# A change to a kernel

A Trainium2 kernel in raw Bass. Each change is traced through the code before it is run; then its result is given, and at the end why.

## The inputs

From the reference program:

~~~python
kernel_name = 'mk_prb_d1_jaxref_r8_49c55d'
_drawn_inputs = setup_inputs
def setup_inputs(seed: int=0):
    np.random.seed(seed)
    _w = jnp.asarray
    def _L0_attn_setup():
        import jax, jax.numpy as jnp
        import numpy as np
        D_MODEL = 256
        HEADS = 16
        HEAD_DIM = D_MODEL // HEADS
        key = jax.random.key(seed)
        k1, k2, k3 = jax.random.split(key, 3)
        B, S = (1, 256)
        x = jax.random.normal(k1, (B, S, D_MODEL), dtype=jnp.float32)
        Wqkv_w = jax.random.normal(k2, (D_MODEL + 2 * HEAD_DIM, D_MODEL), dtype=jnp.float32) * D_MODEL ** (-0.5)
        Wqkv_b = jnp.zeros((D_MODEL + 2 * HEAD_DIM,), dtype=jnp.float32)
        out_w = jax.random.normal(k3, (D_MODEL, D_MODEL), dtype=jnp.float32) * D_MODEL ** (-0.5)
        out_b = jnp.zeros((D_MODEL,), dtype=jnp.float32)
        return {'x': x, 'Wqkv_w': Wqkv_w, 'Wqkv_b': Wqkv_b, 'out_w': out_w, 'out_b': out_b}
    _L0_attn_in = _L0_attn_setup()
    def _L0_ffn_setup():
        import jax, jax.numpy as jnp
        import numpy as np
        D_MODEL = 256
        FFN_HIDDEN = 256
        N_EXPERTS = 16
        TOP_K = 4
        key = jax.random.key(seed)
        k1, k2, k3, k4, k5 = jax.random.split(key, 5)
        scale = 1.0 / np.sqrt(D_MODEL)
        x = jax.random.normal(k1, (2, 512, D_MODEL), dtype=jnp.float32)
        w_router = jax.random.normal(k2, (N_EXPERTS, D_MODEL), dtype=jnp.float32) * scale
        w_gate = jax.random.normal(k3, (N_EXPERTS, D_MODEL, FFN_HIDDEN), dtype=jnp.float32) * scale
        w_up = jax.random.normal(k4, (N_EXPERTS, D_MODEL, FFN_HIDDEN), dtype=jnp.float32) * scale
        w_down = jax.random.normal(k5, (N_EXPERTS, FFN_HIDDEN, D_MODEL), dtype=jnp.float32) * (1.0 / np.sqrt(FFN_HIDDEN))
        return {'x': x, 'w_router': w_router, 'w_gate': w_gate, 'w_up': w_up, 'w_down': w_down}
    _L0_ffn_in = _L0_ffn_setup()
    _d = {'L0_attn_x': _L0_attn_in['x'], 'L0_attn_Wqkv_w': _L0_attn_in['Wqkv_w'], 'L0_attn_Wqkv_b': _L0_attn_in['Wqkv_b'], 'L0_attn_out_w': _L0_attn_in['out_w'], 'L0_attn_out_b': _L0_attn_in['out_b'], 'L0_ffn_w_router': _L0_ffn_in['w_router'], 'L0_ffn_w_gate': _L0_ffn_in['w_gate'], 'L0_ffn_w_up': _L0_ffn_in['w_up'], 'L0_ffn_w_down': _L0_ffn_in['w_down']}
    _x0 = _d['L0_attn_x']
    _d['L0_attn_x'] = jax.random.normal(jax.random.fold_in(jax.random.key(seed), 1), (8, 256, 256), dtype=_x0.dtype)
    del _x0
    return _d
def setup_inputs(seed=0):
    import zlib
    import numpy as np
    out = dict(_drawn_inputs(seed))
    spreads = {'L0_attn_Wqkv_b': (0.0, 0.1), 'L0_attn_out_b': (0.0, 0.1)}
    factors = {}
    for name, (base, spread) in spreads.items():
        noise = np.random.default_rng([zlib.crc32(name.encode()), seed]).standard_normal(out[name].shape)
        drawn = base * np.exp(spread * noise) if base else spread * noise
        out[name] = jnp.asarray(drawn.astype(out[name].dtype))
    for name, factor in factors.items():
        out[name] = (out[name] * factor).astype(out[name].dtype)
    return out
~~~

## The kernel

This version passes the check below. Parts that the changes do not touch are left out, as marked.

~~~python
from contextlib import ExitStack
import concourse.bass as bass
from concourse import mybir
ALU = mybir.AluOpType
ACT = mybir.ActivationFunctionType
AX = mybir.AxisListType
F32 = mybir.dt.float32
F32R = mybir.dt.float32r
BF16 = mybir.dt.bfloat16
I32 = mybir.dt.int32
U32 = mybir.dt.uint32
P = 128
# ... lines 13 to 17 left out
        self.eng, self.sem, self.n = eng, sem, 0
# ... lines 19 to 22 left out
def attention_and_experts(nc, x, wqkv, bqkv, wout, bout, wrouter, wgate, wup, wdown, out):
    B, S, D = x.shape
    E, _, F = wgate.shape
    T = B * S
    NT = T // P
    HD = (wqkv.shape[0] - D) // 2
    H = D // HD
    KC = D // P
    FC = F // P
    GT = 4
    NG = NT // GT
    GW = GT * P
    HALF = S // 2
    NU = 4
    QC = 32
    NB = 12
    NHP = H // NU
    RING = 4
    KBUF = 3
    MT = (T * TOP_K + E * (P - 1)) // P
    TURNS, REST = MT // RING, MT % RING
    NOROW = T
    assert (D, S, F, HD, E, KC, FC) == (2 * P, 2 * P, 2 * P, 16, 16, 2, 2) and T & (T - 1) == 0
# ... lines 46 to 49 left out
    xn_d = nc.dram_tensor("xn_d", (T, D), F32).ap()
    q_d = nc.dram_tensor("q_d", (2 * B, 2, KC, P, HALF), F32).ap()
    k_d = nc.dram_tensor("k_d", (2, HD, T), F32).ap()
    slots_d = nc.dram_tensor("slots_d", (P * MT, 2), I32).ap()
    odd_d = nc.dram_tensor("odd_d", (T, D), F32).ap()
    with ExitStack() as ctx:
        def sb(name, shape, dt=F32):
            return ctx.enter_context(nc.sbuf_tensor(name, shape, dt))
# ... lines 58 to 67 stand in the diff
        pt = sb("pt", [P, 2, NU, H * QC])
        ct = sb("ct", [P, 2, NHP, P])
        out_buf = sb("out_buf", [P, 4 * D])
# ... lines 71 to 77 stand in the diff
        ident = sb("ident", [P, P])
        ident_b = sb("ident_b", [P, P], BF16)
        below = sb("below", [P, P], BF16)
        ones_b = sb("ones_b", [P, P], BF16)
        from_q = sb("from_q", [P, QC])
        after_q = sb("after_q", [P, NU, P])
        wqT = sb("wqT", [P, KC, D])
        wvrkT = sb("wvrkT", [P, KC, 48])
        woT = sb("woT", [P, KC, D])
# ... lines 87 to 89 left out
        bo = sb("bo", [P, D])
# ... lines 91 to 95 left out
        logits = sb("logits", [P, NT, E])
        probs = sb("probs", [P, NT, E])
# ... lines 98 to 101 left out
        iota_e = sb("iota_e", [P, E])
        onehot = out_buf[:].rearrange("p (t k e) -> p t k e", t=NT, k=TOP_K)
        chosen = sb("chosen", [P, NT, E], BF16)
        PADT = NT // 2
        scan_t = sb("scan_t", [P, 2, PADT + NT, E])
        PADE = E // 2
        scan_e = sb("scan_e", [P, 2, PADE + E])
        ntile_i = sb("ntile_i", [P, E], I32)
        first_row = sb("first_row", [P, E])
# ... lines 111 to 113 left out
        slot_pf = sb("slot_pf", [P, NT, TOP_K])
        row_coef = sb("row_coef", [P, NT, TOP_K, 2], I32)
        tile_no = sb("tile_no", [1, MT])
        tile_ge = scan_t[0:1].rearrange("p a t e -> p (a t e)").bitcast(BF16)[:, 0:MT * E].rearrange("p (j e) -> p j e", j=MT)
        tile_ef = sb("tile_ef", [1, MT])
        tile_e = sb("tile_e", [1, MT], I32)
        slots = sb("slots", [P, MT + RING, 2], I32)
        get_row = sb("get_row", [P, MT + RING], I32)
# ... lines 122 to 130 stand in the diff
                found.append(region[:, at:at + n])
                at += n
            assert at <= WORK
            return found
        v_xn, v_xnT, v_qhl, v_khl, v_vr, v_wo = carve(
            early, [2 * GT * D, 2 * KC * GW, 2 * KC * GW, 2 * GW, GW, KC * D])
        xn = v_xn.rearrange("p (b u d) -> p b u d", b=2, u=GT)
        xnT = v_xnT.rearrange("p (b c t) -> p b c t", b=2, c=KC)
        qhl = v_qhl.bitcast(F32R).rearrange("p (a m t) -> p a m t", a=2, m=KC)
        khl = v_khl.bitcast(F32R).rearrange("p (a t) -> p a t", a=2)
        vr = v_vr
        v_wn, = carve(early, [KC * D + D], at=2 * GT * D + 2 * KC * GW)
# ... lines 143 to 149 stand in the diff
        sg = v_s.rearrange("p (b f) -> p b f", b=2)
        hh = v_h.rearrange("p (b f) -> p b f", b=2)
        hT = v_hT.rearrange("p (b c t) -> p b c t", b=2, c=FC)
        ys = v_y.rearrange("p (r d) -> p r d", r=RING)
        x_in = [sem(f"x_in{g}") for g in range(NG)]
        w_in = sem("w_in")
        b_in = sem("b_in")
        wo_in = sem("wo_in")
# ... lines 158 to 169 left out
        xn_stored = [sem(f"xn_stored{b}") for b in range(2)]
# ... lines 171 to 181 left out
        vrT_ps = sem("vrT_ps")
# ... lines 183 to 185 left out
        shifted = sem("shifted")
        exped = sem("exped")
        chosen_ready = sem("chosen_ready")
        place_ps = sem("place_ps")
        route_ready = sem("route_ready")
        tile_e_ready = sem("tile_e_ready")
        list_init = sem("list_init")
        init_stored = sem("init_stored")
# ... lines 194 to 200 stand in the diff
        max_done = sem("max_done")
        max_joined = sem("max_joined")
# ... lines 203 to 209 stand in the diff
        ct_ready = sem("ct_ready")
        c_ps = sem("c_ps")
        rden_ready = sem("rden_ready")
        ctx_ready = sem("ctx_ready")
        t_ps = sem("t_ps")
        cxt_ready = sem("cxt_ready")
        o_ps = sem("o_ps")
        o_added = sem("o_added")
        gathered = [sem(f"gathered{r}") for r in range(RING)]
        y_sent = [sem(f"y_sent{r}") for r in range(RING)]
# ... lines 220 to 234 left out
        N_EXP = 3 * B
        block = ctx.enter_context(nc.Block())
        def ctx_bank(b, qt):
            return 0 if (b, qt) == (B - 1, 1) else 6
        def out_bank(b, qt):
            return 1 if (b, qt) == (B - 1, 1) else 7
        def tiles_on(r):
            return TURNS + (r < REST)
        def block_of(n):
            half, kt, u = ((0, 0), (1, 0), (1, 1))[n // NU] + (n % NU,)
            return half, u, (NU + 1 + u if kt else NU if half else u)
        @block.sync
        def _(sp):
            def load_x(g):
                sp.dma_start(xs[:, g * GT:(g + 1) * GT, :],
# ... lines 250 to 254 left out
            sp.dma_start(wq_nat, wqkv[0:D, :].rearrange("(m p) d -> p m d", p=P)).then_inc(w_in, 16)
            sp.dma_start(wvrk_nat[0:16, :], wqkv[D + HD:D + 2 * HD, :]).then_inc(w_in, 16)
            sp.dma_start(wvrk_nat[16:32, :], wrouter).then_inc(w_in, 16)
            sp.dma_start(wvrk_nat[32:48, :], wqkv[D:D + HD, :]).then_inc(w_in, 16)
            load_x(1)
            for m in range(KC):
                sp.dma_start(bq[:, m:m + 1], bqkv[m * P:(m + 1) * P].rearrange("(h d a) -> d h a", d=HD, a=1),
                             allow_slow_non_contiguous=True).then_inc(b_in, 16)
            sp.wait_ge(consts, 1)
            sp.dma_start(bvrk[0:16, :], column(bqkv[D + HD:D + 2 * HD])).then_inc(b_in, 16)
            sp.dma_start(bvrk[32:48, :], column(bqkv[D:D + HD])).then_inc(b_in, 16)
            sp.dma_start(wo_nat, wout.rearrange("(m p) d -> p m d", p=P)).then_inc(wo_in, 16)
            load_x(2)
            load_x(3)
            sp.dma_start(bo[:, :], bout.partition_broadcast(P)).then_inc(bo_in, 16)
            def load_k(start, stop):
                sp.wait_ge(k_stored, 32 * (stop // GW))
                for r in range(4):
                    sp.dma_start(k_all[16 * r:16 * r + 16, start:stop].bitcast(F32), k_d[r // 2, :, start:stop]
# ... lines 274 to 282 stand in the diff
            def store_xn(g):
                sp.wait_ge(xn_ready, GT * (g + 1))
                sp.dma_start(xn_d[g * GW:(g + 1) * GW, :].rearrange("(u p) d -> p u d", p=P), xn[:, g % 2]
                             ).then_inc(xn_stored[g % 2], 16)
            zeros = scan_t[:, 0].rearrange("p t e -> p (t e)")[:, 0:D]
            sp.dma_start(odd_d.rearrange("(u p) d -> p u d", p=P), zeros.unsqueeze(1).to_broadcast([P, NT, D])
                         ).then_inc(odd_zeroed, 16)
            store_xn(0)
            for g in range(NG):
                cols = slice(g * GW, (g + 1) * GW)
                sp.wait_ge(kl_ready, g + 1)
                for a in range(2):
# ... lines 295 to 304 stand in the diff
                sp.wait_ge(ql_ready, KC * (g + 1))
                for a in range(2):
                    for m in range(KC):
                        sp.dma_start(q_d[4 * g:4 * g + 4, a, m].rearrange("b p t -> p b t"),
                                     qhl[:, a, m].rearrange("p (b t) -> p b t", b=4).bitcast(F32)).then_inc(q_stored, 16)
                if g == 1:
                    load_k(0, GW)
# ... lines 312 to 333 stand in the diff
                         slots_d.rearrange("(p j) a -> p (j a)", p=P)).then_inc(list_in, 16)
            for start, stop in ((0, (B - 1) * S), ((B - 1) * S, T)):
                sp.wait_ge(o_added, 2 * (stop // S))
                sp.dma_start(out_rows[start:stop, :].rearrange("(u p) d -> p u d", p=P),
                             xs[:, start // P:stop // P, :]).then_inc(base_stored, 16)
            sp.wait_ge(base_stored, 32)
            sp.wait_ge(merged, 16)
        @block.gpsimd
        def _(pool):
# ... lines 343 to 345 left out
            for t in (ident, ident_b):
                const(pool.memset(t[:, :], 0.0))
            for t in (ident, ident_b):
                const(pool.affine_select(out=t[:, :], in_=t[:, :], compare_op=ALU.not_equal, fill=1.0, base=0,
                                   pattern=[[-1, P]], channel_multiplier=1))
            const(pool.memset(from_q[:], 1.0))
            const(pool.memset(after_q[:], 0.0))
            const(pool.memset(below[:], 1.0))
            const(pool.affine_select(out=from_q[:], in_=from_q[:], compare_op=ALU.is_ge, fill=0.0, base=-64,
                               pattern=[[-1, QC]], channel_multiplier=1))
            const(pool.affine_select(out=after_q[:], in_=after_q[:], compare_op=ALU.not_equal, fill=MASKED, base=63,
                               pattern=[[-QC, NU], [1, P]], channel_multiplier=-1))
# ... lines 358 to 364 left out
            const(pool.iota(iota_e[:], [[1, E]], base=0, channel_multiplier=0,
                      allow_small_or_imprecise_dtypes=True))
            const(pool.iota(row_coef[:, :, :, 0], [[P, NT], [0, TOP_K]], base=0, channel_multiplier=1))
            const(pool.iota(tile_no[:], [[1, MT]], base=0, channel_multiplier=0,
                      allow_small_or_imprecise_dtypes=True))
            pool.iota(slots[:], [[0, MT + RING], [-NOROW, 2]], base=NOROW, channel_multiplier=0
                      ).then_inc(list_init, 1)
            const(pool.affine_select(out=after_q[:], in_=after_q[:], compare_op=ALU.is_ge, fill=MASKED, base=95 * P * P + QC,
                               pattern=[[QC, NU], [-1, P]], channel_multiplier=-P * P))
            for r in range(KBUF):
                const(pool.tensor_copy(ks[64:96, r, 0:NU], after_q[64:96]))
# ... lines 376 to 381 stand in the diff
                for t in range(GT * g, GT * (g + 1)):
                    pool.tensor_tensor(xs[:, t, :], xs[:, t, :], bo[:, :], ALU.add).then_inc(xb_ready, 1)
            for g in range(NG):
                add_bias(g)
            def copy_k(b):
                pool.wait_ge(k_all_in, 64 if b < 2 else 128)
                if b >= KBUF:
                    pool.wait_ge(s_ps, (b - KBUF + 1) * NB)
                for at, n, kt in ((0, NU + 1, 0), (NU + 1, NU, 1)):
# ... lines 391 to 415 stand in the diff
                b = 2 + t // 3
                if t % 3 == 0 and KBUF <= b < B:
                    copy_k(b)
                    pool.wait_ge(k_ready, 2 * b + 2)
                for k in range(TOP_K):
                    pool.indirect_dma_start(
                        slots_d, bass.IndirectOffsetOnAxis(ap=slot_i[:, t, k:k + 1], axis=0),
                        row_coef[:, t, k, :], None, bounds_check=last_slot, oob_is_err=False,
# ... lines 424 to 426 left out
            pool.wait_ge(s_ps, NB * (B - 1))
            def gather(j):
                if j >= RING:
                    pool.wait_ge(xgT_ps, j - RING + 1)
                pool.indirect_dma_start(
                    xg[:, j % RING, :], None, xn_d, bass.IndirectOffsetOnAxis(ap=get_row[:, j:j + 1], axis=0),
                    bounds_check=last_row, oob_is_err=False).then_inc(gathered[j % RING], 16)
            def send(j):
# ... lines 435 to 437 left out
                elif j == 1:
                    pool.wait_ge(odd_zeroed, 16)
                else:
                    pool.wait_ge(y_sent[(j - 2) % RING], 16 * ((j - 2) // RING + 1))
                pool.indirect_dma_start(
                    odd_d if j % 2 else out_rows, bass.IndirectOffsetOnAxis(ap=slots[:, j, 0:1], axis=0), ys[:, j % RING, :], None,
                    bounds_check=last_row, oob_is_err=False, compute_op=ALU.add).then_inc(y_sent[j % RING], 16)
            AHEAD = RING - 1
# ... lines 446 to 455 left out
            for r in range(RING):
# ... lines 457 to 464 left out
        def _(pe):
            pe.wait_ge(masks, 4)
            pe.wait_ge(w_in, 16 * N_W)
            for c in range(KC):
                for m in range(KC):
                    last = pe.transpose(bank[:, 6, c * D + m * P:c * D + (m + 1) * P],
                                        wq_nat[:, m, c * P:(c + 1) * P], ident[:, :])
            last.then_inc(w_ps, 1)
            for c in range(KC):
                last = pe.transpose(bank[:, 5, c * 48:(c + 1) * 48], wvrk_nat[0:48, c * P:(c + 1) * P],
                                    ident[0:48, 0:48])
            last.then_inc(w_ps, 1)
            def transpose_x(g):
# ... lines 478 to 480 left out
                for u in range(GT):
                    pe.wait_ge(xn_ready, GT * g + u + 1)
                    for c in range(KC):
                        t = pe.transpose(bank[:, XT_BANK[g % 2] + c, u * P:(u + 1) * P], xn[:, g % 2, u, c * P:(c + 1) * P],
                                         ident[:, :])
                        if u == GT - 1:
                            t.then_inc(xT_ps, 1)
            def project(g):
# ... lines 489 to 498 left out
                if 0 < g < NG - 1:
# ... lines 500 to 509 left out
            for c in range(KC):
                for m in range(KC):
                    last = pe.transpose(bank[:, 7, c * D + m * P:c * D + (m + 1) * P],
                                        wo_nat[:, m, c * P:(c + 1) * P], ident[:, :])
            last.then_inc(w_ps, 1)
            pe.wait_ge(w_act, 2)
            for g in range(NG):
                project(g)
                if g == 0:
                    transpose_x(1)
                pe.wait_ge(vr_ready, g + 1)
                if g:
                    pe.wait_ge(vl_ready, g)
                for u in range(GT):
                    t = pe.transpose(bank[:, 5, u * 32:(u + 1) * 32], vr[0:32, u * P:(u + 1) * P],
                                     ident[0:32, 0:32])
# ... lines 526 to 539 stand in the diff
                pe.matmul(bank[:, N % 3, :], k, q, start=True, stop=True).then_inc(p1_ps, 1)
# ... lines 541 to 552 stand in the diff
                pe.matmul(bank[:, 3 + N % 2, :], k, q, start=True, stop=True).then_inc(s_ps, 1)
            def weigh_v(b, g):
                G = 3 * b + g
                half, kt = ((0, 0), (1, 0), (1, 1))[g]
                pe.wait_ge(exp_done, NU * (G + 1))
                if kt == 0 and 2 * b + half:
                    pe.wait_ge(ct_ready, 2 * b + half)
                weights = pt[:, G % 2].rearrange("p u (h j q) -> p j h u q", h=NHP, j=4)
# ... lines 561 to 564 left out
            def context(b, qt):
                pe.wait_ge(ct_ready, 2 * b + qt + 1)
                if (b, qt) == (0, 0):
                    pe.wait_ge(route_ready, 1)
                else:
                    pe.wait_ge(ctx_ready, 2 * b + qt)
                for h in range(NHP):
                    t = pe.transpose(bank[:, ctx_bank(b, qt), h * P:(h + 1) * P], ct[:, qt, h, :], ident[:, :])
# ... lines 573 to 582 stand in the diff
            def project_out(b, qt):
                pe.wait_ge(cxt_ready, 2 * b + qt + 1)
                for c in range(KC):
# ... lines 586 to 597 stand in the diff
                            weigh_v(b - 1, 2)
                            transpose_context(b - 1, 0)
# ... lines 600 to 617 stand in the diff
                pe.wait_ge(chosen_ready, len(CHOICE_PARTS))
                flat = chosen[:].rearrange("p t e -> p (t e)")
                pe.matmul(bank[:, 6, 0:NT * E], below[:, :], flat, start=True, stop=True)
                pe.matmul(bank[:, 6, NT * E:2 * NT * E], ones_b[:, :], flat, start=True, stop=True).then_inc(place_ps, 1)
            pe.wait_ge(masks, 19 + 4 * KBUF)
            pe.wait_ge(vl_ready, NG)
            pe.wait_ge(ql_ready, KC * NG)
            for n in range(NB):
# ... lines 626 to 632 stand in the diff
            project_out(B - 1, 0)
            pe.wait_ge(experts_in, 16 * N_EXP)
            pe.wait_ge(tile_e_ready, 1)
            def tile_xT(j, r, came):
                pe.wait_ge(gathered[r], came)
                for c in range(KC):
                    t = pe.transpose(bank[:, 7, c * P:(c + 1) * P], xg[:, r, c * P:(c + 1) * P], ident[:, :])
                t.then_inc(xgT_ps, 1)
            def expert(j):
                return pe.value_load(tile_e[0:1, bass.ds(j, 1)], min_val=0, max_val=E - 1)
            def tile_gate_up(j, buf, e):
                pe.wait_ge(xgT_ready, j + 1)
                for c in range(KC):
                    mm = pe.matmul(bank[:, 2 + buf, :], xT[:, buf, c, :],
                                   wgu[:, bass.ds(e * KC + c, 1), :], start=(c == 0), stop=(c == KC - 1))
                mm.then_inc(gu_ps, 1)
            def tile_hT(j, buf):
                pe.wait_ge(h_ready, j + 1)
                for c in range(FC):
                    t = pe.transpose(bank[:, 6, c * P:(c + 1) * P], hh[:, buf, c * P:(c + 1) * P], ident[:, :])
                t.then_inc(hT_ps, 1)
            def tile_down(j, buf, e):
                pe.wait_ge(hT_ready, j + 1)
                for c in range(FC):
                    mm = pe.matmul(bank[:, 4 + buf, 0:D], hT[:, buf, c, :],
                                   wdn[:, bass.ds(e * FC + c, 1), :], start=(c == 0), stop=(c == FC - 1))
                mm.then_inc(dn_ps, 1)
            def tiles(base, turn, first, n=RING):
                es = {}
                for u in range(n):
# ... lines 663 to 667 left out
                    if not (n == REST and u == n - 1):
                        tile_xT(j + 1, (u + 1) % RING, turn * 16 + (32 if u == RING - 1 else 16))
# ... lines 670 to 675 left out
            def last_output(u):
                if u == 0:
                    context(B - 1, 1)
                if u == 1:
                    transpose_context(B - 1, 1)
                if u == 2:
                    project_out(B - 1, 1)
            weigh_v(B - 1, 2)
            pe.wait_ge(o_added, 2 * B - 1)
            tile_xT(0, 0, 16)
            tiles(0, 0, True)
            with pe.Fori(1, TURNS) as i:
                tiles(i * RING, i, False)
            tiles(TURNS * RING, TURNS, False, REST)
# ... lines 690 to 696 left out
        def _(act):
# ... lines 698 to 725 left out
            for g in range(NG):
                act.wait_ge(proj_ps, 3 * g + 1)
                if g:
                    act.wait_ge(vrT_ps, g)
# ... lines 730 to 735 left out
                if 0 < g < NG - 1:
# ... lines 737 to 755 left out
                act.wait_ge(vrT_ps, g + 1)
                vl = bank[:, 5, 0:GT * 32].rearrange("p (u c) -> p u c", u=GT)
                act.activation(v_all[:, g * GT:(g + 1) * GT, 0:HD], vl[:, :, 0:HD], ACT.Copy)
                act.activation(logits[:, g * GT:(g + 1) * GT, :], vl[:, :, HD:HD + E], ACT.Copy
                               ).then_inc(vl_ready, 1)
            exp_logits(2)
            def exp_scores(b, n):
                N = b * NB + n
                G = N // NU
                act.wait_ge(s_ps, N + 1)
                if n % NU == 0 and G >= 2:
                    act.wait_ge(pv_ps, G - 1)
                act.activation(pt[:, G % 2, n % NU, :], bank[:, 3 + N % 2, :], ACT.Exp).then_inc(exp_done, 1)
            def keep_context(b, qt):
                act.wait_ge(pv_ps, 3 * b + 2 * qt + 1)
                if b:
                    act.wait_ge(c_ps, 2 * b + qt - 1)
                act.activation(ct[:, qt].rearrange("p h t -> p (h t)"), bank[:, 5, :], ACT.Copy).then_inc(ct_ready, 1)
            def keep_cxt(b, qt):
                act.wait_ge(t_ps, 2 * b + qt + 1)
                act.activation(cxt[:, qt].rearrange("p c t -> p (c t)"), bank[:, out_bank(b, qt), 0:D], ACT.Copy
                               ).then_inc(cxt_ready, 1)
# ... lines 778 to 798 stand in the diff
            for b in range(B):
                batch(b)
            keep_cxt(B - 1, 0)
            def tile_silu(j, buf):
                act.wait_ge(gu_ps, j + 1)
                act.activation(sg[:, buf, :], bank[:, 2 + buf, 0:F], ACT.Silu).then_inc(silu_ready, 1)
            def tile_xT(j, buf):
                act.wait_ge(xgT_ps, j + 1)
                act.activation(xT[:, buf].rearrange("p c t -> p (c t)"), bank[:, 7, 0:D], ACT.Copy
                               ).then_inc(xgT_ready, 1)
            def tile_y(j, r, sent):
# ... lines 810 to 812 left out
                act.activation(ys[:, r, :], bank[:, 4 + r % 2, 0:D], ACT.Copy).then_inc(y_ready, 1)
            def tiles(base, turn, first, n=RING):
                for u in range(n):
# ... lines 816 to 819 left out
                    if first and u == 1:
                        keep_cxt(B - 1, 1)
                    if u < 2 and not first:
                        tile_y(j - 2, u + 2, None if isinstance(turn, int) and turn == 1 else turn * 16 - 16)
                    elif u >= 2:
                        tile_y(j - 2, u - 2, None if first else turn * 16)
            keep_context(B - 1, 1)
            tile_xT(0, 0)
            tiles(0, 0, True)
            tiles(RING, 1, False)
            with act.Fori(2, TURNS) as i:
                tiles(i * RING, i, False)
            tiles(TURNS * RING, TURNS, False, REST)
            for j in (MT - 2, MT - 1):
                tile_y(j, j % RING, 16 * (j // RING))
        @block.vector
        def _(dve):
            ln = Steps(dve, dve_ln)
            def normalise(g):
# ... lines 839 to 853 left out
                if g >= 2:
                    dve.wait_ge(xT_ps, 2 * (g - 1))
                    dve.wait_ge(xn_stored[g % 2], 16 * (g // 2))
# ... lines 857 to 871 left out
            def choose(part):
                start, stop = CHOICE_PARTS[part]
                ts = slice(start * GT, stop * GT)
                def spread(ap, n):
                    return ap.unsqueeze(2).to_broadcast([P, (stop - start) * GT, n])
                dve.wait_ge(vl_ready, stop)
                rt(dve.tensor_reduce(rowstat[:, ts], logits[:, ts], AX.X, ALU.max))
                dve.tensor_tensor(logits[:, ts], logits[:, ts], spread(rowstat[:, ts], E), ALU.subtract
# ... lines 880 to 883 left out
                rt(dve.tensor_tensor(probs[:, ts], probs[:, ts], spread(rowstat[:, ts], E), ALU.mult))
# ... lines 885 to 897 left out
                rt(dve.tensor_tensor(choice[:, start * GT * TOP_K:stop * GT * TOP_K],
                                     top_ef[:, ts].rearrange("p t k -> p (t k)").unsqueeze(2).to_broadcast([P, n, E]),
                                     iota_e[:].unsqueeze(1).to_broadcast([P, n, E]), ALU.is_equal))
# ... lines 901 to 903 left out
            for g in range(NG):
# ... lines 905 to 923 left out
            scanned_e = scan_e[:, (E.bit_length() - 1) % 2]
# ... lines 925 to 927 left out
            def sum_over_tiles():
                dve.wait_ge(place_ps, 1)
                dve.wait_ge(odd_zeroed, 16)
                rt(dve.tensor_copy(probs[:].rearrange("p t e -> p (t e)"), bank[:, 6, 0:NT * E]))
                rt(dve.tensor_copy(scan_t[:, 0, PADT:, :], bank[:, 6, NT * E:2 * NT * E].rearrange("p (t e) -> p t e", t=NT)))
# ... lines 933 to 937 left out
            def first_rows():
# ... lines 939 to 943 left out
                while step < E:
                    rt(dve.tensor_tensor(scan_e[:, 1 - esrc, PADE:], scan_e[:, esrc, PADE:],
                                         scan_e[:, esrc, PADE - step:PADE + E - step], ALU.add))
# ... lines 947 to 949 left out
            def choice_slots():
                rt(dve.tensor_tensor(probs[:], probs[:], before, ALU.add))
                rt(dve.tensor_tensor(probs[:], probs[:], first_row[:].unsqueeze(1).to_broadcast([P, NT, E]),
# ... lines 953 to 966 left out
            def tile_experts():
                rt(dve.tensor_tensor(tile_ge, tile_no[:].unsqueeze(2).to_broadcast([1, MT, E]),
                                     end[0:1].unsqueeze(1).to_broadcast([1, MT, E]), ALU.is_ge))
                rt(dve.tensor_reduce(tile_ef[:], tile_ge, AX.X, ALU.add))
                dve.tensor_scalar(tile_e[:], tile_ef[:], float(E - 1), None, ALU.min).then_inc(tile_e_ready, 1)
            mx = Steps(dve, dve_mx)
            def row_max(b, n):
# ... lines 974 to 989 stand in the diff
                dve.tensor_tensor(nm[:, 1, :], nm_f[:, :], nm[:, 0, :].bitcast(F32), ALU.subtract).then_inc(nm_ready, 1)
            def normalise_context(b, qt):
                dve.wait_ge(c_ps, b * 2 + (qt + 1))
                c = bank[:, ctx_bank(b, qt), :].rearrange("p (h v) -> p h v", h=H)
                dve.reciprocal(rden[:, qt, :], c[:, :, HD]).then_inc(rden_ready, 1)
                dve.wait_ge(rden_ready, b * 2 + (qt + 1))
                dve.tensor_tensor(ctx_n[:, qt].rearrange("p (h v) -> p h v", h=H), c[:, :, 0:HD],
                                  rden[:, qt, :].unsqueeze(2).to_broadcast([P, H, HD]), ALU.mult
                                  ).then_inc(ctx_ready, 1)
            def add_out(b, qt):
                dve.wait_ge(o_ps, b * 2 + (qt + 1))
# ... lines 1001 to 1030 stand in the diff
            slot_numbers()
            dve.wait_ge(xb_ready, NT)
            for b in range(B):
                if b == B - 1:
                    tile_experts()
                batch(b)
            add_out(B - 1, 0)
            def tile_h(j, buf):
                dve.wait_ge(silu_ready, j + 1)
                dve.scalar_tensor_tensor(out=hh[:, buf, :], in0=sg[:, buf, :],
                                         scalar=slots[:, bass.ds(j, 1), 1].bitcast(F32),
                                         in1=bank[:, 2 + buf, F:2 * F], op0=ALU.mult, op1=ALU.mult
                                         ).then_inc(h_ready, 1)
            def tile_hT(j, buf):
                dve.wait_ge(hT_ps, j + 1)
                dve.tensor_copy(hT[:, buf].rearrange("p c t -> p (c t)"), bank[:, 6, 0:F]).then_inc(hT_ready, 1)
            def tiles(base, first, n=RING):
                for u in range(n):
                    tile_h(base + u, u % 2)
                    if first:
                        if u == 0:
                            normalise_context(B - 1, 1)
                        if u == 2:
                            add_out(B - 1, 1)
# ... lines 1055 to 1057 left out
            with dve.Fori(1, TURNS) as i:
                tiles(i * RING, False)
            tiles(TURNS * RING, False, REST)
# ... lines 1061 to 1081 left out
~~~

## The check

Each version is built for the chip and then run in the instruction-level simulator with its race detector on. The run must end, and the outputs must be finite and agree with the reference within bounds. A version can fail by a data race, a semaphore race, a deadlock, NaN or inf, wrong values, a read of memory that it has not written, or a refusal by the build. The simulator fills memory that was never written with NaN and refuses most reads of bytes that still belong to an earlier tile. The race detector takes semaphore waits and drains, with what follows from them, as order. Queue order serves between TensorE's matmuls and transposes, except in the row-tile case below; on another engine it does not order a compute instruction's write after an earlier compute instruction's read, whatever the distance. It also counts as data races, when nothing orders them, two engines on one PSUM bank and 32-partition quadrant, reads included; two matmuls from different row tiles of one tiling mode into one bank and quadrant; and two Pool instructions in which different Q7 cores both read or both write the same 16 partitions, the cores being counted from each operand's start partition. A wait on an engine's compute instruction covers its earlier compute instructions. Most reads of SBUF or PSUM bytes last written under another tensor's name are refused, padding included.

## Change 1, to the kernel above

~~~diff
--- before.py
+++ after.py
@@ -58,10 +58,13 @@
         def sem(name):
             return ctx.enter_context(nc.semaphore(name))
         bank = ctx.enter_context(nc.psum_tensor("bank", [P, 8, 512], F32))
+        with nc.sbuf_tensor("wgu_low", [P, (E - 4) * KC, 2 * F], F32) as wgu_low:
+            with nc.sbuf_tensor("qs_wgu", [P, 2, H, HALF], F32R) as qs_wgu:
+                pass
         wgu = sb("wgu", [P, E * KC, 2 * F])
         wdn = sb("wdn", [P, E * FC, D])
         xs = sb("xs", [P, NT, D])
-        k_all = wgu[0:64, (E - 2) * KC:, :].rearrange("p r f -> p (r f)").bitcast(F32R)
+        k_all = wdn[0:64, (E - 4) * FC:, :].rearrange("p r f -> p (r f)").bitcast(F32R)
         KV = 2 * NU + 1
         ks = sb("ks", [P, KBUF, KV, P], F32R)
         v_all = sb("v_all", [P, NT, VW])
@@ -71,7 +74,7 @@
         ctx_n = out_buf[:, 0:2 * D].rearrange("p (a d) -> p a d", a=2)
         cxt = out_buf[:, 2 * D:].rearrange("p (a c t) -> p a c t", a=2, c=KC)
         rden = sb("rden", [P, 2, H])
-        pmax = sb("pmax", [P, 2, H, NU])
+        pmax = sb("pmax", [P, 2, 2, H, NU])
         pmax1 = sb("pmax1", [P, H, NU])
         nm_f = sb("nm_f", [P, QC])
         nm = sb("nm", [P, 2, QC], F32R)
@@ -122,9 +125,10 @@
         WORK = 32 * 256
         with nc.sbuf_tensor("early", [P, WORK], F32) as early:
             pass
-        with nc.sbuf_tensor("qs", [P, 2, 2, H, HALF], F32R) as qs:
+        with nc.sbuf_tensor("qs_late", [P, 2, 2, H, HALF], F32R) as qs_late:
             pass
         late = sb("late", [P, WORK])
+        qs = [qs_wgu[:], qs_late[:, 0], qs_late[:, 1]]
         def carve(region, spans, at=0):
             found = []
             for n in spans:
@@ -143,7 +147,7 @@
         wq_nat = v_wn[:, 0:KC * D].rearrange("p (m d) -> p m d", m=KC)
         wvrk_nat = v_wn[:, KC * D:KC * D + D]
         wo_nat = v_wo.rearrange("p (m d) -> p m d", m=KC)
-        v_xg, v_xT, v_s, v_h, v_hT, v_y = carve(late, [RING * D, 2 * D, 2 * F, 2 * F, 2 * F, RING * D])
+        v_xg, v_xT, v_s, v_h, v_hT, v_y = carve(late, [RING * D, 2 * D, 2 * F, 2 * F, 2 * F, RING * D], at=WORK // 2)
         assert (2 * RING * D + 2 * D + 6 * F) * 2 <= WORK
         xg = v_xg.rearrange("p (r d) -> p r d", r=RING)
         xT = v_xT.rearrange("p (b c t) -> p b c t", b=2, c=KC)
@@ -194,7 +198,7 @@
         scattered = [sem(f"scattered{b}") for b in range(2)]
         list_in = sem("list_in")
         rows_ready = sem("rows_ready")
-        q_in = [[sem(f"q_in{b}{h}") for h in range(2)] for b in range(2)]
+        q_in = [[sem(f"q_in{b}{h}") for h in range(2)] for b in range(3)]
         k_ready = sem("k_ready")
         qs_padded = sem("qs_padded")
         p1_ps = sem("p1_ps")
@@ -203,7 +207,7 @@
         dve_mx = sem("dve_mx")
         nm_ps = sem("nm_ps")
         nm_ready = sem("nm_ready")
-        m_in = [sem(f"m_in{b}") for b in range(2)]
+        m_in = [sem(f"m_in{b}") for b in range(3)]
         s_ps = sem("s_ps")
         exp_done = sem("exp_done")
         pv_ps = sem("pv_ps")
@@ -274,9 +278,9 @@
                                  ).then_inc(k_all_in, 16)
             def load_q(b, half):
                 for r in range(4):
-                    sp.dma_start(qs[16 * r:16 * r + 16, b % 2, half].rearrange("p (m h) t -> p m (h t)", m=KC).bitcast(F32),
+                    sp.dma_start(qs[b % 3][16 * r:16 * r + 16, half].rearrange("p (m h) t -> p m (h t)", m=KC).bitcast(F32),
                                  q_d[2 * b + half, r % 2].rearrange("m (d h) t -> d m (h t)", d=HD)
-                                 ).then_inc(q_in[b % 2][half], 16)
+                                 ).then_inc(q_in[b % 3][half], 16)
             sp.wait_ge(list_init, 1)
             sp.dma_start(slots_d.rearrange("(p j) a -> p (j a)", p=P),
                          slots[:, 0:MT, :].rearrange("p j a -> p (j a)")).then_inc(init_stored, 16)
@@ -295,10 +299,7 @@
                     sp.dma_start(k_d[a, :, cols], khl[32:48, a, :].bitcast(F32)).then_inc(k_stored, 16)
                 if g < NG - 1:
                     store_xn(g + 1)
-                else:
-                    for r in range(2):
-                        sp.wait_ge(xn_stored[r], 16 * NG // 2)
-                    sp.wait_ge(vrT_ps, NG)
+                if g == 2:
                     sp.wait_ge(q_stored, 64)
                     for half in range(2):
                         load_q(0, half)
@@ -312,22 +313,25 @@
             def load_m(b):
                 sp.wait_ge(nm_ready, b + 1)
                 for a in range(2):
-                    sp.dma_start(qs[96 + a:97 + a, b % 2].rearrange("o e h t -> o (e h t)").bitcast(F32),
-                                 nm[:, a, :].bitcast(F32)).then_inc(m_in[b % 2], 16)
+                    sp.dma_start(qs[b % 3][96 + a:97 + a].rearrange("o e h t -> o (e h t)").bitcast(F32),
+                                 nm[:, a, :].bitcast(F32)).then_inc(m_in[b % 3], 16)
             load_k(GW, T)
+            for r in range(2):
+                sp.wait_ge(xn_stored[r], 16 * NG // 2)
+            sp.wait_ge(vrT_ps, NG)
+            for half in range(2):
+                load_q(1, half)
             sp.wait_ge(q_stored, 64 * NG)
             sp.wait_ge(w_ps, 3)
+            load_m(0)
             for half in range(2):
-                load_q(1, half)
-            load_m(0)
+                load_q(2, half)
             for b in range(B - 1):
-                if b < B - 2:
-                    sp.wait_ge(s_ps, b * NB + NU)
-                    load_q(b + 2, 0)
                 load_m(b + 1)
-                if b < B - 2:
-                    sp.wait_ge(s_ps, b * NB + NB)
-                    load_q(b + 2, 1)
+                if b + 3 < B:
+                    sp.wait_ge(s_ps, (b + 1) * NB)
+                    for half in range(2):
+                        load_q(b + 3, half)
             for b in range(2):
                 sp.wait_ge(scattered[b], 16 * TOP_K * NT // 2)
             sp.dma_start(slots[:, 0:MT, :].rearrange("p j a -> p (j a)"),
@@ -376,6 +380,12 @@
                 const(pool.tensor_copy(ks[64:96, r, NU + 1:], after_q[64:96]))
                 const(pool.memset(ks[64:96, r, NU].bitcast(F32), 0.0))
                 const(pool.memset(ks[96:128, r].bitcast(F32), 1.0))
+            def from_rows(buf):
+                for half in range(2):
+                    pool.tensor_copy(qs[buf][64:96, half].rearrange("p h (u q) -> p (h u) q", q=QC),
+                                     from_q[64:96].unsqueeze(1).to_broadcast([32, H * NU, QC])).then_inc(qs_padded, 1)
+            from_rows(0)
+            pool.wait_ge(qs_padded, 2)
             def add_bias(g):
                 pool.wait_ge(bo_in, 16)
                 pool.wait_ge(xn_ready, GT * (g + 1))
@@ -391,25 +401,21 @@
                     keys = k_all[:, b * S + kt * P:b * S + (kt + 1) * P]
                     pool.tensor_copy(ks[0:64, b % KBUF, at:at + n], keys.unsqueeze(1).to_broadcast([64, n, P])
                                      ).then_inc(k_ready, 1)
-            def from_rows(buf):
-                for half in range(2):
-                    pool.tensor_copy(qs[64:96, buf, half].rearrange("p h (u q) -> p (h u) q", q=QC),
-                                     from_q[64:96].unsqueeze(1).to_broadcast([32, H * NU, QC])).then_inc(qs_padded, 1)
+            copy_k(0)
+            copy_k(1)
             pool.wait_ge(vrT_ps, NG)
             for r in range(2):
                 pool.wait_ge(xn_stored[r], 16 * NG // 2)
             pool.wait_ge(xb_ready, NT)
-            copy_k(0)
-            from_rows(0)
-            copy_k(1)
+            from_rows(1)
             pool.wait_ge(w_ps, 3)
             pool.wait_ge(q_stored, 64 * NG)
             pool.wait_ge(k_stored, 32 * NG)
-            from_rows(1)
+            from_rows(2)
             copy_k(2)
             pool.wait_ge(init_stored, 16)
             last_slot = pool.to_reg(P * MT - 1)
-            pool.wait_ge(qs_padded, 4)
+            pool.wait_ge(qs_padded, 6)
             pool.wait_ge(k_ready, 6)
             pool.wait_ge(route_ready, 1)
             for t in range(NT):
@@ -526,14 +532,14 @@
                 t.then_inc(vrT_ps, 1)
             def queries(b, n, rows):
                 half, u, kv = block_of(n)
-                return ks[0:rows, b % KBUF, kv, :], qs[0:rows, b % 2, half, :, u * QC:(u + 1) * QC]
+                return ks[0:rows, b % KBUF, kv, :], qs[b % 3][0:rows, half, :, u * QC:(u + 1) * QC]
             def scores_for_max(b, n):
                 N = b * NB + n
                 if n == 0:
                     pe.wait_ge(k_ready, 2 * b + 2)
                 if n % NU == 0 and n < 2 * NU:
-                    pe.wait_ge(q_in[b % 2][n // NU], 64 * (b // 2 + 1))
-                    pe.wait_ge(qs_padded, 2 * (b % 2) + n // NU + 1)
+                    pe.wait_ge(q_in[b % 3][n // NU], 64 * (b // 3 + 1))
+                    pe.wait_ge(qs_padded, 2 * (b % 3) + n // NU + 1)
                 if N >= 3:
                     pe.wait_ge(max_done, N - 2)
                 k, q = queries(b, n, 96)
@@ -541,12 +547,12 @@
             def transpose_max(b):
                 pe.wait_ge(max_joined, b + 1)
                 if b >= 2:
-                    pe.wait_ge(o_added, 2 * b - 2)
-                pe.transpose(bank[:, 7, 0:P], pmax[:].rearrange("p a h u -> p (a h u)"), ident[:, :]).then_inc(nm_ps, 1)
+                    pe.wait_ge(o_added, 2 * b - 3)
+                pe.transpose(bank[:, 7, 0:P], pmax[:, b % 2].rearrange("p a h u -> p (a h u)"), ident[:, :]).then_inc(nm_ps, 1)
             def scores(b, n):
                 N = b * NB + n
                 if n == 0:
-                    pe.wait_ge(m_in[b % 2], 32 * (b // 2 + 1))
+                    pe.wait_ge(m_in[b % 3], 32 * (b // 3 + 1))
                 if N >= 2:
                     pe.wait_ge(exp_done, N - 1)
                 k, q = queries(b, n, 98)
@@ -573,10 +579,9 @@
                 t.then_inc(c_ps, 1)
             def transpose_context(b, qt):
                 pe.wait_ge(ctx_ready, 2 * b + qt + 1)
-                if qt == 0:
-                    pe.wait_ge(nm_ready, min(b + 2, B))
-                elif (b, qt) != (B - 1, 1):
-                    pe.wait_ge(o_added, 2 * b + 1)
+                if (b, qt) != (B - 1, 1):
+                    pe.wait_ge(nm_ready, min(b + 2 + qt, B))
+                    pe.wait_ge(o_added, 2 * b + qt)
                 for c in range(KC):
                     t = pe.transpose(bank[:, out_bank(b, qt), c * P:(c + 1) * P], ctx_n[:, qt, c * P:(c + 1) * P], ident[:, :])
                 t.then_inc(t_ps, 1)
@@ -586,12 +591,15 @@
                     mm = pe.matmul(bank[:, out_bank(b, qt), D:2 * D], cxt[:, qt, c, :], woT[:, c, :], start=(c == 0),
                                    stop=(c == KC - 1))
                 mm.then_inc(o_ps, 1)
-            LATE_START = {0: (0,), 1: (1,), 2: (2,), 7: (3, 4), 8: (5, 6), 9: (7, 8), 10: (9, 10), 11: (11,)}
+            AHEAD_MAX = NB + NB // 2
+            LATE_START = {0: (6,), 1: (7,), 2: (8,), 6: (9,), 7: (10,), 8: (11,), 9: (12, 13), 10: (14, 15), 11: (16, 17)}
+            def ahead(b, s):
+                for n in [NB + n for n in LATE_START.get(s, ())] if b == 0 else [b * NB + s + AHEAD_MAX]:
+                    if n < B * NB:
+                        scores_for_max(n // NB, n % NB)
             def batch(b):
                 for s in range(NB):
-                    if b < B - 1:
-                        for n in LATE_START.get(s, ()) if b == 0 else (s,):
-                            scores_for_max(b + 1, n)
+                    ahead(b, s)
                     scores(b, s)
                     if b:
                         if s == 1:
@@ -600,18 +608,18 @@
                         if s == 3:
                             context(b - 1, 1)
                             project_out(b - 1, 0)
-                        if s == 7:
+                        if s == 9:
                             transpose_context(b - 1, 1)
-                        if s == 9:
+                        if s == 11:
                             project_out(b - 1, 1)
                     if s == 5:
                         weigh_v(b, 0)
+                    if s == (7 if b else 8) and b < B - 1:
+                        transpose_max(b + 1)
                     if s == 8:
                         context(b, 0)
                     if s == 9:
                         weigh_v(b, 1)
-                if b < B - 1:
-                    transpose_max(b + 1)
             def count_choices():
                 pe.wait_ge(masks, 11)
                 pe.wait_ge(xT_act, 2 * NG - 1)
@@ -626,7 +634,10 @@
                 scores_for_max(0, n)
                 if n == 2:
                     count_choices()
-            transpose_max(0)
+            for n in range(NB // 2):
+                scores_for_max(1, n)
+                if n == 1:
+                    transpose_max(0)
             for b in range(B):
                 batch(b)
             transpose_context(B - 1, 0)
@@ -778,21 +789,28 @@
             def load_experts(b, which):
                 src = (wgate, wup, wdown)[which][bass.ds(b * (E // B), E // B)].rearrange("e (c p) f -> p (e c) f", p=P)
                 rows = bass.ds(b * (E // B * KC), E // B * KC)
-                if b == B - 1 and which == 0:
-                    act.wait_ge(k_ready, 2 * B)
+                if b >= B - 2:
+                    if which == 2:
+                        act.wait_ge(k_ready, 2 * B)
+                    else:
+                        act.wait_ge(s_ps, NB * (B - 1))
                 dst = wdn[:, rows, :] if which == 2 else wgu[:, rows, which * F:(which + 1) * F]
                 act.dma_start(dst, src).then_inc(experts_in, 16)
             def batch(b):
                 for s in range(NB):
                     exp_scores(b, s)
-                    if s in (3, 5, 7):
+                    if b < B - 2 and s in (3, 5, 7):
                         load_experts(b, s // 2 - 1)
+                    if b == B - 2 and s in (3, 5):
+                        load_experts(B - 2 + s // 5, 2)
+                    if b == B - 1 and s < 4:
+                        load_experts(B - 2 + s // 2, s % 2)
                     if b:
                         if s == 1:
                             keep_cxt(b - 1, 0)
                         if s == 2:
                             keep_context(b - 1, 1)
-                        if s == 8:
+                        if s == 10:
                             keep_cxt(b - 1, 1)
                     if s == 6:
                         keep_context(b, 0)
@@ -974,16 +992,16 @@
                 N = b * NB + n
                 half, u, kv = block_of(n)
                 dve.wait_ge(p1_ps, N + 1)
-                found = pmax1[:, :, u] if kv > NU else pmax[:, half, :, u]
+                found = pmax1[:, :, u] if kv > NU else pmax[:, b % 2, half, :, u]
                 dve.tensor_reduce(found, bank[:, N % 3, :].rearrange("p (h q) -> p h q", h=H), AX.X, ALU.max,
                                   apply_transpose=True).then_inc(max_done, 1)
             def join_max(b):
                 dve.wait_ge(max_done, NB * (b + 1))
-                dve.tensor_tensor(pmax[:, 1], pmax[:, 1], pmax1[:], ALU.max).then_inc(max_joined, 1)
+                dve.tensor_tensor(pmax[:, b % 2, 1], pmax[:, b % 2, 1], pmax1[:], ALU.max).then_inc(max_joined, 1)
             def split_max(b):
                 dve.wait_ge(nm_ps, b + 1)
                 if b:
-                    dve.wait_ge(m_in[(b - 1) % 2], 32 * ((b - 1) // 2 + 1))
+                    dve.wait_ge(m_in[(b - 1) % 3], 32 * ((b - 1) // 3 + 1))
                 mx(dve.tensor_reduce(nm_f[:, :], bank[:, 7, 0:P].rearrange("p (g q) -> p q g", q=QC), AX.X, ALU.max,
                                      negate=True))
                 mx(dve.tensor_copy(nm[:, 0, :], nm_f[:, :]))
@@ -1001,30 +1019,34 @@
                 tile = xs[:, 2 * b + qt, :]
                 dve.tensor_tensor(tile, tile, bank[:, out_bank(b, qt), D:2 * D], ALU.add).then_inc(o_added, 1)
             def batch(b):
-                ahead = b < B - 1
                 for s in range(NB):
-                    if ahead:
-                        row_max(b + 1, s)
-                    elif s == 6:
+                    n = b * NB + s + NB + NB // 2
+                    if n < B * NB:
+                        row_max(n // NB, n % NB)
+                    if s == 5 and b < B - 1:
+                        join_max(b + 1)
+                    if b == B - 1 and s == 6:
                         dve.wait_ge(list_in, 16)
                         dve.tensor_scalar(get_row[:, :], slots[:, :, 0], T - 1, None, ALU.bitwise_and
                                           ).then_inc(rows_ready, 1)
                     if b:
                         if s == 4:
+                            add_out(b - 1, 0)
+                        if s == 5:
                             normalise_context(b - 1, 1)
-                        if s == 5:
-                            add_out(b - 1, 0)
-                        if s == 10:
+                        if s == 11:
                             add_out(b - 1, 1)
-                if ahead:
-                    join_max(b + 1)
-                normalise_context(b, 0)
-                if ahead:
-                    split_max(b + 1)
+                    if s == 8 and b < B - 1:
+                        split_max(b + 1)
+                    if s == 10:
+                        normalise_context(b, 0)
             for n in range(NB):
                 row_max(0, n)
             join_max(0)
+            row_max(1, 0)
             split_max(0)
+            for n in range(1, NB // 2):
+                row_max(1, n)
             sum_over_tiles()
             first_rows()
             choice_slots()
~~~

### Trace

**Step 1, the hunks.**
- Allocation: `wgu_low` (12·2·512·4 = 48 KiB) and `qs_wgu` (16 KiB) are opened and closed before `wgu` (64 KiB); `k_all` moves into `wdn` rows 24–31.
- `pmax` gains a batch parity, +512 bytes.
- `qs` becomes three buffers: `qs_wgu` and the halves of `qs_late`; the expert scratch moves to `late` at 4096.
- `q_in` and `m_in` get three entries.
- SP: `load_q(0)` at `g == 2`, `load_q(1)` later, new refill loop.
- Pool: `from_rows(0)` before `add_bias`, `copy_k(0)` and `copy_k(1)` earlier, `from_rows(2)` added.
- PE: max pass 18 blocks ahead, `transpose_max` at s=7 or 8, bank 7 waits, shifted stages.
- ACT: loads of experts 12–15 reordered. DVE: reordered to match.

**Step 2, shapes and aliases.** `k_all` has 8·256 = 2048 = T columns. `qs_wgu` starts 48 KiB in, so it covers `wgu` rows 24–31, provided addresses are reused as the `early` idiom already relies on. `early` is carved xn 0–2047, xnT 2048–4095, qhl 4096–6143, khl, vr, wo to 8191. So `qs[1]` covers xn and xnT, and `qs[2]` covers qhl, khl, vr, wo and `v_wn`. The late carve sums 1024+4·512+1024 = 4096, ending at 8192. The space total cannot be formed; growth is 512 bytes.

**Step 3, are the first fills ordered after the old contents?** `load_q(1)` follows `xn_stored` 32 each and `vrT_ps` NG, which end all reads of xn and xnT. `load_q(2)` follows those plus `q_stored` 256, `w_ps` 3 and, inside `load_k(GW, T)`, `k_stored` 128. Pool's `from_rows(1)` and `from_rows(2)` stand behind the same waits. `load_q(0)` touches bytes nothing else uses early, since `wgu` loads for b<6 stay in rows 0–23. It waits `q_stored` 64 while group 1's stores may be issued. Whether those could fill the count depends on qhl's rewrite waiting for group 0's stores; qhl has no group index, and the lines that rewrite it are left out. The earlier version waited for the same 64 with three groups issued.

**Step 4, Pool cores.** `from_rows` on partitions 64–95 is served by cores counted from 64, `add_bias` by cores counted from 0. Do they clash? `pool.wait_ge(qs_padded, 2)` separates `from_rows(0)` from `add_bias`, and `pool.wait_ge(xb_ready, NT)` separates `add_bias` from `from_rows(1)`. `copy_k` uses partitions 0–63 with cores 0–3, the same as `add_bias`, and disjoint partitions from `from_rows`.

**Step 5, refills of qs.** SP runs load_m(0), load_q(2), then b=0: load_m(1), `s_ps` 12, load_q(3); b=1: load_m(2), `s_ps` 24, load_q(4); b=4: load_m(5), `s_ps` 60, load_q(7); b=5 and 6: load_m(6), load_m(7). Buffer of batch b+3 is that of batch b, whose scores end at 12(b+1). load_m(7) writes `qs[1]`, last used by batch 4, covered by 60. Counts: batches 3, 4, 5 wait `q_in` 128 and `m_in` 64; batches 6 and 7 wait 192 and 96, the third load of each entry. Padding waits are 1,2 / 3,4 / 5,6 by buffer.
Liveness: scores_for_max(3,0) is index 36 = 12+6+18, at batch 1 s=6, long after `s_ps` 12. scores_for_max(7,0) falls at batch 5 s=6; `copy_k(7)` needs `s_ps` 60, met at the end of batch 4.

**Step 6, startup.** PE: blocks (0,0..11), (1,0), (1,1), transpose_max(0), (1,2..5). Block (1,1), N=13, waits `max_done` 11. DVE: row_max(0,*), join_max(0), row_max(1,0), split_max(0), row_max(1,1..5). Block (1,3) waits 13, given by row_max(1,0); (1,4) waits 14, after split_max(0), whose `nm_ps` PE has already issued. Buffer 1 is loaded before `load_m(0)` blocks SP on `nm_ready`, so no cycle forms.

**Step 7, batch 0.** LATE_START gives (1,6..8) at s=0–2, (1,9..11) at 6–8, (2,0..5) at 9–11; batch 1 s=0 then takes index 30 = (2,6). DVE joins batch 1 at its s=5 after row_max(1,11); PE asks for `max_joined` 2 at s=8, after issuing (1,11). DVE reaches split_max(1) after row_max(2,2), issued at PE s=10; N=27 there needs row_max(2,0) only, N=29 row_max(2,2). `m_in[0]` 32 is load_m(0). Nothing circular.

**Step 8, pmax and pmax1.** DVE queue order does not protect a write after a read. join_max(b) reads `pmax1`; row_max(b+1,8) rewrites it after `p1_ps` of a block that PE issues in batch b at s=2, after transpose_max(b), which waited for `max_joined`. For batch 1 that block comes after transpose_max(0). row_max(b+2,0) rewrites `pmax[:, b % 2]` after a block issued in batch b s=6, while transpose_max(b) was issued in batch b−1 or at startup. Both are ordered through PE.

**Step 9, bank 7.** In batch b≥1: transpose_context(b−1,0) at s=1 waits `nm_ready` b+1 and `o_added` 2b−2, so split_max(b) and add_out(b−2,1) are done. project_out at s=3 waits ACT's copy. transpose_max(b+1) at s=7 waits `o_added` 2(b+1)−3 = 2b−1, which is add_out(b−1,0) at DVE s=4. transpose_context(b−1,1) at s=9 waits `nm_ready` b+2 (split_max(b+1), DVE s=8) and 2b−1. project_out(b−1,1) at s=11 waits the copy at ACT s=10; the next batch waits `o_added` 2b. For transpose_max(1), join_max(1) follows split_max(0) on DVE, so `max_joined` 2 covers its read. At b=7 the minimum caps at 8, reached.

**Step 10, bank 6, ctx_n and DVE order.** context(b,0) at s=8 waits `ctx_ready` 2b, from DVE s=5; context(b−1,1) at s=3 waits 2b−1, from DVE s=10 of the batch before. `ctx_n` writes follow `c_ps`, issued after the earlier transposes. DVE s=4 needs `o_ps` from PE s=3, and s=5 needs `c_ps` from s=3; PE first needs them at s=7 and s=8.

**Step 11, experts.** Count: 6·3 + 2 + 4 = 24 = `N_EXP`. `wdn` rows 24–31 wait `k_ready` 16, after every copy out of `k_all`. `wgu` rows 24–31 wait `s_ps` 84; batch 6 is the last on `qs_wgu`, batch 7 uses `qs[1]`. Gathers into `late` from 4096 also wait 84; batch 5 was the last on `qs[2]`. `xg` and the other scratch are written under `late` before being read.

**Step 12, tail banks.** context(7,1) uses bank 0, last read by row_max of N=93, covered by `ctx_ready` 15. Bank 2, last read for N=95, is covered by `o_added` 15 before the expert tiles.

**Step 13, weighing.** No fault remains. The riskiest new access is transpose_max inside the batch on bank 7, between the two output projections; `pe.wait_ge(o_added, 2 * b - 3)` together with `nm_ready` `min(b + 2 + qt, B)` closes it. The residual doubt lies in left-out lines and address reuse for `qs_wgu`. The forecast is a pass.

Verdict before the run: it passes the check (chance of passing: 83 in 100).

### Result

The version passed the check. It also gave the right result on a Trainium2 chip.

## Why change 1 passed

A near version failed with a data race:

~~~text
RaceCondition: Single-core race (core 0)
READ(pmax) without proper synchronization with prior op WRITE(pmax) which is DVE instruction #166, but this READ is only synchronized with DVE instructions through #165.
Prior Instruction I-3294 : DVE TensorReduce wait:S[p1_ps]>=13 out=[dt.float32@pmax_set:[[128, 128], [4, 16]]] in=[dt.float32@bank_set:[[4096, 128], [32, 16], [1, 32]]] op=AluOpType.max axis=AxisListType.X apply_transpose=True  update:S[max_done]++1
[cut]
~~~

From that version to this one:

~~~diff
--- before.py
+++ after.py
@@ -75,5 +75,5 @@
         cxt = out_buf[:, 2 * D:].rearrange("p (a c t) -> p a c t", a=2, c=KC)
         rden = sb("rden", [P, 2, H])
-        pmax = sb("pmax", [P, 2, H, NU])
+        pmax = sb("pmax", [P, 2, 2, H, NU])
         pmax1 = sb("pmax1", [P, H, NU])
         nm_f = sb("nm_f", [P, QC])
@@ -549,5 +549,5 @@
                 if b >= 2:
                     pe.wait_ge(o_added, 2 * b - 3)
-                pe.transpose(bank[:, 7, 0:P], pmax[:].rearrange("p a h u -> p (a h u)"), ident[:, :]).then_inc(nm_ps, 1)
+                pe.transpose(bank[:, 7, 0:P], pmax[:, b % 2].rearrange("p a h u -> p (a h u)"), ident[:, :]).then_inc(nm_ps, 1)
             def scores(b, n):
                 N = b * NB + n
@@ -993,10 +993,10 @@
                 half, u, kv = block_of(n)
                 dve.wait_ge(p1_ps, N + 1)
-                found = pmax1[:, :, u] if kv > NU else pmax[:, half, :, u]
+                found = pmax1[:, :, u] if kv > NU else pmax[:, b % 2, half, :, u]
                 dve.tensor_reduce(found, bank[:, N % 3, :].rearrange("p (h q) -> p h q", h=H), AX.X, ALU.max,
                                   apply_transpose=True).then_inc(max_done, 1)
             def join_max(b):
                 dve.wait_ge(max_done, NB * (b + 1))
-                dve.tensor_tensor(pmax[:, 1], pmax[:, 1], pmax1[:], ALU.max).then_inc(max_joined, 1)
+                dve.tensor_tensor(pmax[:, b % 2, 1], pmax[:, b % 2, 1], pmax1[:], ALU.max).then_inc(max_joined, 1)
             def split_max(b):
                 dve.wait_ge(nm_ps, b + 1)
~~~

The easiest place to break is `pmax` at the start. PE issues the blocks (1,0) and (1,1) before `transpose_max(0)`, and DVE runs `row_max(1, 0)` right after `join_max(0)`. That write waits only for `p1_ps` 13, which the block (1,0) gives before the transpose is issued. `transpose_max(0)` waits for `max_joined` 1, so it is ordered after `join_max(0)` but not against the next DVE write.

In the near version both touch one `pmax`. The message names I-3294, a TensorReduce with `wait:S[p1_ps]>=13`, as DVE #166, and says that the read is synchronized only through #165. The reader is likely `transpose_max(0)`, and #165 likely `join_max(0)`.

Here `pmax[:, b % 2, half, :, u]` sends batch 1 to the other copy. Copy 0 is next written by `row_max(2, 0)`, after a block that PE issues at s=9 of batch 0, behind `transpose_max(0)`. Later, block (b+2,0) is issued at s=6 of batch b, behind `transpose_max(b)` in batch b−1. The rule, from the message and the stated check, is that a semaphore wait covers only what precedes its increment.

The kernel before the change needed one copy only: `transpose_max(b)` was issued before any block of batch b+1.

The trace in hindsight. The forecast was right. Step 8 decided it: it orders the next write of each `pmax` copy through PE. It does not spell out the pair that the copy separates, `row_max(1, 0)` against `transpose_max(0)`, and step 13 ranks bank 7 as riskier than `pmax`, where the near version failed. One detail of step 8 is false: for b=0 PE issues the block (2,0) at s=9, as `LATE_START` and step 7 give it, not at s=6; it still comes after `transpose_max(0)`, so the conclusion holds. Step 3 left open whether `q_stored` 64 could be filled partly by group 1's stores, since the rewriting lines of qhl are left out; the detector reported nothing there and the chip result was right, though no printed line proves the order. Step 2 rested on address reuse for `qs_wgu`; the pass supports it.

To carry over. When a change lets a producer run into the next batch before another engine has read this batch's result, check whether the reader's semaphore also orders the producer's next write; if it does not, either order that write after the reader or give the buffer a copy per batch parity, with the reuse of each copy ordered after its reader.
